# A change to a kernel

A Trainium2 kernel in raw Bass. Each change is traced through the code before it is run; then its result is given, and at the end why.

## The inputs

From the reference program:

~~~python
kernel_name = 'mk_dlrm_tower_d1_rec_r8_8ffcb0'
~~~

The reference program's inputs, by name, type and shape:

~~~text
dense_ctx: float32 [512, 16]
ids: int32 [512, 40]
tbl_0: float32 [1250, 16]
tbl_1: float32 [1250, 16]
tbl_2: float32 [125000, 16]
tbl_3: float32 [1250, 16]
tbl_4: float32 [1250, 16]
tbl_5: float32 [125000, 16]
tbl_6: float32 [12500, 16]
tbl_7: float32 [1000, 16]
tbl_8: float32 [1250, 16]
tbl_9: float32 [1250, 16]
tbl_10: float32 [1000, 16]
tbl_11: float32 [125000, 16]
tbl_12: float32 [125000, 16]
tbl_13: float32 [12500, 16]
tbl_14: float32 [12500, 16]
tbl_15: float32 [125000, 16]
tbl_16: float32 [1000, 16]
tbl_17: float32 [1250, 16]
tbl_18: float32 [12500, 16]
tbl_19: float32 [1250, 16]
tbl_20: float32 [1250, 16]
tbl_21: float32 [1000, 16]
tbl_22: float32 [1250, 16]
tbl_23: float32 [12500, 16]
tbl_24: float32 [1000, 16]
tbl_25: float32 [1250, 16]
tbl_26: float32 [125000, 16]
tbl_27: float32 [1000, 16]
tbl_28: float32 [1250, 16]
tbl_29: float32 [12500, 16]
tbl_30: float32 [125000, 16]
tbl_31: float32 [125000, 16]
tbl_32: float32 [1250, 16]
tbl_33: float32 [1250, 16]
tbl_34: float32 [1000, 16]
tbl_35: float32 [125000, 16]
tbl_36: float32 [125000, 16]
tbl_37: float32 [125000, 16]
tbl_38: float32 [125000, 16]
tbl_39: float32 [1250, 16]
W_top1: float32 [400, 512]
b_top1: float32 [512]
W_top2: float32 [512, 256]
b_top2: float32 [256]
W_top3: float32 [256, 1]
L0_rec_k0: float32 [128, 40, 40]
L0_rec_k1: float32 [128, 128, 40]
L0_rec_k2: float32 [128, 128, 40]
~~~

## The kernel

This version passes the check below.

~~~python
import concourse.bass as bass
from concourse import mybir
from contextlib import ExitStack
B, M, D, O = 512, 40, 16, 128
P = 128
BT = B // P
GROUP = 512
GPB = P * D // GROUP
TPG = GROUP // P
SB = P // D
NTILES = B * D // P
MT = 65
MH = M + 1
KD = M // 2 + 1
KC = 3
NC0 = KD // KC
PR = KC * M
ROLLS = M + KC * NC0 - 1
NR = 4
BANK = 512
MB = BANK // O
NCH = M // MB
YB = 5
OWNER = "ADADADADAD"
NA, ND = OWNER.count("A"), OWNER.count("D")
STT = ND * MB
FOLDS = NA - 2
MERGE = 3
CTX = 16
H1, H2 = 512, 256
XT_SLOT = 2
XT_AT = (28, 31, 34, 37)
XTOK_AT, PROD_AT, PROD_APART, L0_LAG = 3, 3, 4, 6
GATHER_TILES = 10
GATHER_EARLY = 11
MERGE_AT = (3, 3, 3)
G_AT = 9
def position(step):
    if step == "xtok":
        return XTOK_AT
    if step == "x1":
        return position(f"l0_{NC0 - 1}") + 1
    if step[:2] == "xt":
        return XT_AT[int(step[2:])]
    kind, c = step[:-1], int(step[-1])
    return int(PROD_AT + PROD_APART * c) + (L0_LAG if kind == "l0_" else 0)
def prep_steps(slot, last=False):
    if last and slot == GPB - 1:
        return []
    names = [f"xt{q}" for q in range(4)] * (slot in (-1, XT_SLOT) and not last)
    names += ["xtok"] + [f"{kind}{c}" for kind in ("prod", "l0_") for c in range(NC0)] + ["x1"]
    if slot == -1:
        return names
    return sorted(names, key=position)
def rank(c):
    return OWNER[:c + 1].count(OWNER[c])
def sel_use(u, slot, step):
    if slot < 0:
        return 4 if step == "xtok" else int(step[2:])
    if step == "xtok":
        return 5 + 8 * u + slot + 4 * (slot > XT_SLOT)
    return 5 + 8 * u + XT_SLOT + 1 + int(step[2:])
def chunk(u, slot, c):
    k = NC0 * (slot + 1) + c
    return GPB * NC0 * u + k, k % NR, GPB * NC0 // NR * u + k // NR
def build(nc, ids, tables, k0a, k0b, k1, k2, ctxT, w1, w1c, b1, w2, b2, w3, ident_in, mask_in, scratch, out):
    f32, f32r, i32 = mybir.dt.float32, mybir.dt.float32r, mybir.dt.int32
    ALU = mybir.AluOpType
    ACT = mybir.ActivationFunctionType
    AX = mybir.AxisListType
    ctx = ExitStack()
    where = {}
    with ctx:
        def sb(name, shape, dt=f32):
            t = ctx.enter_context(nc.sbuf_tensor(name, shape, dt))
            row = 4
            for n in shape[1:]:
                row *= n
            where[name] = nc.sbuf_base - -(-row // 32) * 32
            return t
        def over(home, name, shape, dt=f32, skip=0):
            return nc.alloc_sbuf_tensor_at(name, shape, dt, offset=where[home] + skip)
        def bank(name):
            return ctx.enter_context(nc.psum_tensor(name, [P, BANK], f32))
        def sem(name):
            return ctx.enter_context(nc.semaphore(name))
        idx = sb("idx", [P, BT, M], i32)
        idx_now = sb("idx_now", [P, M], i32)
        x0g = sb("x0g", [P, MT, D])
        XT = sb("XT", [MT, P * D])
        A3 = sb("A3", [P, GROUP])
        pairs = [sb(f"pairs{i}", [P, GROUP]) for i in range(NR)]
        x1hi = [sb(f"x1hi{i}", [P, GROUP], f32r) for i in range(2)]
        x1lo = [sb(f"x1lo{i}", [P, GROUP], f32r) for i in range(2)]
        xtok = [sb(f"xtok{i}", [P, TPG, M]) for i in range(2)]
        scaled = sb("scaled", [P, NA, BANK])
        fold = [sb(f"fold{i}", [P, BANK]) for i in range(2)]
        chain = [sb(f"chain{i}", [P, BANK]) for i in range(2)]
        x2 = [sb(f"x2_{i}", [P, O]) for i in range(2)]
        diag = [sb(f"diag{i}", [P, MH, SB]) for i in range(2)]
        G = sb("G", [P, MH, SB + B])
        z0 = sb("z0", [P, B])
        k1hi = sb("k1hi", [P, M * O], f32r)
        k1lo = sb("k1lo", [P, M * O], f32r)
        k2s = sb("k2s", [P, M, O])
        w0 = sb("w0", [PR, NC0 * O])
        ident = sb("ident", [P, P])
        mask = sb("mask", [P, SB])
        credit = sb("credit", [1, 8])
        w3s = sb("w3s", [P, H2 // P])
        b1s = sb("b1s", [P, H1 // P])
        b2s = sb("b2s", [P, H2 // P])
        k1raw = over("G", "k1raw", [P, NCH, BANK])
        w0a, w0b = (over("G", f"w0{n}", [PR, NC0 * O], skip=4 * (NCH * BANK + i * NC0 * O))
                    for i, n in enumerate(("a", "b")))
        w1s = [A3, pairs[0], pairs[1]]
        w1cs, ctxs = (over("XT", n, [CTX, H1], skip=4 * H1 * i) for i, n in enumerate(("w1cs", "ctxs")))
        z2 = over("XT", "z2", [P, B], skip=8 * H1)
        w2s = over("x0g", "w2s", [P, H1 // P, H2])
        h1 = scaled
        h2, ys = G[:, 0:2, 0:B], G[0:1, 2, 0:B]
        Y = [bank(f"Y{i}") for i in range(YB)]
        SEL = bank("SEL")
        X1 = bank("X1")
        GB = bank("GB")
        H = [SEL, Y[YB - 1]]
        s_idx, s_k1, s_const, s_w0, s_mlp, s_k2 = [sem(n) for n in (
            "idx_in", "k1_in", "const_in", "w0_in", "mlp_in", "k2_in")]
        s_gzero = sem("x0g_padded")
        s_gather, s_idxnow = sem("gathered"), sem("idx_ready")
        s_k1hi, s_k1lo, s_w0sum, s_dzero, s_dones = [sem(n) for n in (
            "k1hi_ready", "k1lo_ready", "w0_summed", "diag_zeroed", "diag_ones")]
        s_sel = sem("sel_filled")
        s_selE = sem("sel_emptied")
        s_scratch, s_a3 = sem("scratch_written"), sem("a3_in")
        s_roll = [sem(f"rolled_in{i}") for i in range(NR)]
        s_prod, s_l0 = sem("products_ready"), sem("l0_done")
        s_x1hi, s_x1lo, s_x1free = sem("x1_high_ready"), sem("x1_low_ready"), sem("x1_bank_free")
        s_y, s_yA = sem("y_filled"), sem("y_emptied_by_act")
        s_chain = sem("chain_steps")
        s_fold = sem("pool_folds")
        s_merge = sem("tile_sums_merged")
        s_diag, s_G, s_Gout = sem("diag_ready"), sem("g_filled"), sem("g_copied")
        s_z2, s_z2s, s_h1, s_h1s, s_h2, s_h2s, s_yy, s_ys, s_out = [sem(n) for n in (
            "z2_filled", "z2_ready", "h1_filled", "h1_ready", "h2_filled", "h2_ready", "out_filled",
            "out_ready", "stored")]
        block = ctx.enter_context(nc.Block())
        def over_b_tiles(eng, body):
            with eng.Fori(0, BT - 1) as u:
                body(u, False)
            body(BT - 1, True)
        def steps_at(slot, last, p):
            return [n for n in prep_steps(slot, last) if position(n) == p]
        def xtok_ready(u, slot):
            return sel_use(u, slot - 1, "xtok") + 1 if slot else 5 + 8 * u
        @block.sync
        def _(sp):
            sp.dma_start(idx[:, :, :], ids).then_inc(s_idx, 16)
            sp.dma_start(ident[:, :], ident_in).then_inc(s_const, 16)
            sp.dma_start(mask[:, :], mask_in).then_inc(s_const, 16)
            sp.dma_start(k1raw[:, :, :], k1.rearrange("h (c n) -> h c n", n=BANK)).then_inc(s_k1, 16)
            sp.dma_start(w0a[:, :], k0a).then_inc(s_w0, 16)
            sp.dma_start(w0b[:, :], k0b).then_inc(s_w0, 16)
            sp.dma_start(k2s[:, :, :], k2.rearrange("h (m o) -> h m o", o=O)).then_inc(s_k2, 16)
            sp.dma_start(w3s[:, :], w3).then_inc(s_mlp, 16)
            sp.dma_start(b1s[:, :], b1).then_inc(s_mlp, 16)
            sp.dma_start(b2s[:, :], b2).then_inc(s_mlp, 16)
            def write_scratch(t, transposed):
                sp.wait_ge(s_selE, transposed)
                for r in range(0, ROLLS, M):
                    rows = min(M, ROLLS - r)
                    sp.dma_start(scratch[r:r + rows, :], XT[0:rows, :]).then_inc(s_scratch, 16)
                sp.wait_ge(s_scratch, 32 * (t + 1))
            def read_scratch(u, slot):
                g = u * GPB + slot + 1
                def rows(first, step):
                    return bass.AP(scratch.tensor, first * P * D + (slot + 1) % GPB * GROUP,
                                   [[step * P * D, KC], [P * D, M], [1, GROUP]])
                if slot >= 0:
                    sp.wait_ge(s_prod, NC0 * g)
                sp.dma_start(A3[0:PR, :], rows(0, 0)).then_inc(s_a3, 16)
                for c in range(NC0):
                    n, buf, _ = chunk(u, slot, c)
                    if slot >= 0 or c >= NR:
                        sp.wait_ge(s_l0, n - NR + 1)
                    sp.dma_start(pairs[buf][0:PR, :], rows(KC * c, 1)).then_inc(s_roll[buf], 16)
            write_scratch(0, 4)
            read_scratch(0, -1)
            def body(u, last):
                for slot in range(GPB - last):
                    read_scratch(u, slot)
                    if slot == XT_SLOT and not last:
                        sp.wait_ge(s_a3, 16 * (GPB * u + slot + 2))
                        for buf in range(NR):
                            sp.wait_ge(s_roll[buf], 16 * (NC0 * (u + 1)))
                        write_scratch(u + 1, sel_use(u, slot, "xt3") + 1)
            for u in range(BT): body(u, u==BT-1)
            sp.wait_ge(s_x1free, BT * GPB)
            for k in range(3):
                sp.dma_start(w1s[k][:, :], w1[k * P:(k + 1) * P, :]).then_inc(s_mlp, 16)
            sp.dma_start(w1cs[:, :], w1c).then_inc(s_mlp, 16)
            sp.dma_start(ctxs[:, :], ctxT).then_inc(s_mlp, 16)
            sp.dma_start(w2s[:, :, :], w2.rearrange("(c p) n -> p c n", p=P)).then_inc(s_mlp, 16)
            sp.wait_ge(s_ys, 1)
            sp.dma_start(out, ys).then_inc(s_out, 16)
            sp.wait_ge(s_out, 16)
        @block.gpsimd
        def _(pool):
            def take_ids(t):
                nc.gpsimd.tensor_copy(idx_now[:, :], idx[:, t, :]).then_inc(s_idxnow, 1)
                pool.wait_ge(s_idxnow, t + 1)
            def gather(fields):
                for m in fields:
                    nc.gpsimd.indirect_dma_start(
                        x0g[:, m, :], None, tables[m],
                        bass.IndirectOffsetOnAxis(ap=idx_now[:, m:m + 1], axis=0)).then_inc(s_gather, 16)
            pool.wait_ge(s_idx, 16)
            take_ids(0)
            gather(range(M))
            for i in range(2):
                nc.gpsimd.memset(diag[i][:, :, :], 0.0).then_inc(s_dzero, 1)
            pool.wait_ge(s_dzero, 2)
            pool.wait_ge(s_const, 32)
            for i in range(2):
                nc.gpsimd.tensor_copy(diag[i][:, M, :], mask[:, :]).then_inc(s_dones, 1)
            pool.wait_ge(s_dones, 2)
            nc.gpsimd.memset(fold[1][:, :], 0.0).then_inc(s_fold, FOLDS)
            nc.gpsimd.memset(credit[:, 0:1], 0.0).then_inc(s_G, 1)
            nc.gpsimd.memset(credit[:, 1:2], 0.0).then_inc(s_diag, 1)
            pool.wait_ge(s_selE, 4)
            take_ids(1)
            gather(range(GATHER_EARLY))
            def body(u, gathers):
                for tile in range(GPB * TPG):
                    slot, j = tile // TPG, tile % TPG
                    T = u * (GPB * TPG) + tile
                    early = tile - (XT_SLOT + 1) * TPG
                    if gathers == 2 and early == 0:
                        pool.wait_ge(s_selE, sel_use(u, XT_SLOT, "xt3") + 1)
                        take_ids(u + 2)
                    pool.wait_ge(s_selE, xtok_ready(u, slot))
                    pool.wait_ge(s_G, T + 1)
                    nc.gpsimd.tensor_tensor(
                        diag[tile % 2][:, 0:M, :],
                        xtok[slot % 2][:, j, :].unsqueeze(2).to_broadcast([P, M, SB]),
                        mask[:, :].unsqueeze(1).to_broadcast([P, M, SB]), ALU.mult).then_inc(s_diag, 1)
                    sums = fold[tile % 2]
                    pool.wait_ge(s_merge, MERGE * T + 1)
                    for a in range(2, NA):
                        pool.wait_ge(s_yA, NA * (T + 1) + a + 1)
                        if a > 2:
                            pool.wait_ge(s_fold, FOLDS * (T + 1) + a - 2)
                        nc.gpsimd.tensor_tensor(sums[:, :], scaled[:, 1, :] if a == 2 else sums[:, :],
                                                scaled[:, a, :], ALU.add).then_inc(s_fold, 1)
                    if gathers and tile < GATHER_TILES:
                        late = M - GATHER_EARLY
                        gather(range(GATHER_EARLY + late * tile // GATHER_TILES,
                                     GATHER_EARLY + late * (tile + 1) // GATHER_TILES))
                    if gathers == 2 and early >= 0:
                        gather(range(GATHER_EARLY * early // TPG, GATHER_EARLY * (early + 1) // TPG))
            with pool.Fori(0, BT - 2) as u:
                body(u, 2)
            body(BT - 2, 1)
            body(BT - 1, 0)
        @block.scalar
        def _(act):
            def prep(step, u, slot):
                g, par = (u * GPB + slot + 1, (slot + 1) % 2) if slot >= 0 else (0, 0)
                if step == "xtok":
                    act.wait_ge(s_sel, sel_use(u, slot, step) + 1)
                    if slot >= 0:
                        act.wait_ge(s_chain, STT * (TPG * (g - 1) + 1))
                        act.wait_ge(s_diag, TPG * (g - 1) + 1)
                    nc.scalar.activation(xtok[par][:, :, :], SEL[:, 0:TPG * MT].rearrange(
                        "p (j r) -> p j r", r=MT)[:, :, 0:M], ACT.Copy).then_inc(s_selE, 1)
                elif step[:2] == "xt":
                    q = int(step[2:])
                    act.wait_ge(s_sel, sel_use(u, slot, step) + 1)
                    if slot >= 0:
                        act.wait_ge(s_scratch, 32 * (u + 1))
                    nc.scalar.activation(
                        XT[:, :].rearrange("p (b d) -> p d b", d=D)[:, 4 * q:4 * q + 4, :],
                        SEL[0:MT, :].rearrange("p (d b) -> p d b", b=P), ACT.Copy).then_inc(s_selE, 1)
                elif step == "x1":
                    act.wait_ge(s_l0, NC0 * (g + 1))
                    nc.scalar.activation(x1hi[par][:, :], X1[:, :], ACT.Copy).then_inc(s_x1hi, 1)
            def copy_G(T):
                act.wait_ge(s_G, T + 3)
                nc.scalar.activation(
                    G[:, :, bass.ds((T + 1) * SB, SB)],
                    GB[:, 0:MH * SB].rearrange("p (m b) -> p m b", b=SB), ACT.Copy).then_inc(s_Gout, 1)
            act.wait_ge(s_const, 32)
            act.wait_ge(s_k1, 16)
            for c in range(NCH):
                nc.scalar.activation(k1hi[:, c * BANK:(c + 1) * BANK], k1raw[:, c, :], ACT.Copy).then_inc(s_k1hi, 1)
            nc.scalar.activation(credit[:, 2:3], ident[0:1, 0:1], ACT.Copy).then_inc(s_yA, NA)
            nc.scalar.activation(credit[:, 3:4], ident[0:1, 0:1], ACT.Copy).then_inc(s_Gout, 1)
            for step in prep_steps(-1):
                prep(step, 0, -1)
            def body(u, last):
                for slot in range(GPB):
                    for p in range(TPG * NCH):
                        j, c = p // NCH, p % NCH
                        tile = slot * TPG + j
                        T = u * (GPB * TPG) + tile
                        if OWNER[c] == "A":
                            if rank(c) == 1:
                                act.wait_ge(s_chain, STT * T + MB)
                            else:
                                act.wait_ge(s_fold, FOLDS * T + max(rank(c) - 2, 1))
                            if rank(c) == 1:
                                act.wait_ge(s_selE, xtok_ready(u, slot))
                            act.wait_ge(s_y, NCH * T + c + 1)
                            for i in range(MB):
                                m = c * MB + i
                                ins = nc.scalar.activation(
                                    scaled[:, rank(c) - 1, i * O:(i + 1) * O],
                                    Y[(NCH * tile + c) % YB][:, i * O:(i + 1) * O], ACT.Copy,
                                    scale=xtok[slot % 2][:, j, m:m + 1])
                            ins.then_inc(s_yA, 1)
                        for step in steps_at(slot, last, p):
                            prep(step, u, slot)
                        if c == G_AT:
                            copy_G(T - 1)
            over_b_tiles(act, body)
            copy_G(NTILES - 1)
            act.wait_ge(s_z2, 1)
            nc.scalar.activation(z2[:, :], X1[:, :], ACT.Copy).then_inc(s_z2s, 1)
            act.wait_ge(s_mlp, 9 * 16)
            for i in range(H1 // P):
                act.wait_ge(s_h1, i + 1)
                nc.scalar.activation(h1[:, i, :], Y[i][:, :], ACT.Relu, bias=b1s[:, i:i + 1]).then_inc(s_h1s, 1)
            for i in range(H2 // P):
                act.wait_ge(s_h2, i + 1)
                nc.scalar.activation(h2[:, i, :], H[i][:, :], ACT.Relu, bias=b2s[:, i:i + 1]).then_inc(s_h2s, 1)
            act.wait_ge(s_yy, 1)
            nc.scalar.activation(ys, GB[0:1, :], ACT.Copy).then_inc(s_ys, 1)
        @block.vector
        def _(dve):
            def prep(step, u, slot):
                g, par = (u * GPB + slot + 1, (slot + 1) % 2) if slot >= 0 else (0, 0)
                if step[:4] == "prod":
                    _, buf, fills = chunk(u, slot, int(step[4:]))
                    dve.wait_ge(s_a3, 16 * (g + 1))
                    dve.wait_ge(s_roll[buf], 16 * (fills + 1))
                    nc.vector.tensor_tensor(pairs[buf][0:PR, :], pairs[buf][0:PR, :], A3[0:PR, :],
                                            ALU.mult).then_inc(s_prod, 1)
                elif step == "x1":
                    dve.wait_ge(s_x1hi, g + 1)
                    nc.vector.tensor_tensor(x1lo[par][:, :], X1[:, :], x1hi[par][:, :].bitcast(f32),
                                            ALU.subtract).then_inc(s_x1lo, 1)
                    nc.vector.tensor_reduce(z0[:, bass.ds(g * (GROUP // D), GROUP // D)],
                                            X1[:, :].rearrange("p (b d) -> p b d", d=D), AX.X,
                                            ALU.add).then_inc(s_x1free, 1)
            def merge(T, par, k):
                sums = chain[par]
                if k == 0:
                    dve.wait_ge(s_chain, STT * (T + 2))
                    dve.wait_ge(s_fold, FOLDS * (T + 2))
                    a, b, to = sums[:, :], fold[par][:, :], sums[:, :]
                else:
                    dve.wait_ge(s_merge, MERGE * (T + 2) + k)
                    n = BANK >> k
                    a, b = sums[:, 0:n], sums[:, n:2 * n]
                    to = sums[:, 0:n] if k < MERGE - 1 else x2[par][:, :]
                nc.vector.tensor_tensor(to, a, b, ALU.add).then_inc(s_merge, 1)
            nc.vector.memset(x0g[:, M:MT, :], 0.0).then_inc(s_gzero, 1)
            nc.vector.memset(chain[1][:, :], 0.0).then_inc(s_chain, STT)
            nc.vector.memset(credit[:, 4:5], 0.0).then_inc(s_merge, MERGE)
            dve.wait_ge(s_w0, 32)
            nc.vector.tensor_tensor(w0[:, :], w0a[:, :], w0b[:, :], ALU.add).then_inc(s_w0sum, 1)
            for c in range(NCH):
                dve.wait_ge(s_k1hi, c + 1)
                nc.vector.tensor_tensor(k1lo[:, c * BANK:(c + 1) * BANK], k1raw[:, c, :],
                                        k1hi[:, c * BANK:(c + 1) * BANK].bitcast(f32),
                                        ALU.subtract).then_inc(s_k1lo, 1)
            for step in prep_steps(-1):
                prep(step, 0, -1)
            def body(u, last):
                for slot in range(GPB):
                    for p in range(TPG * NCH):
                        j, c = p // NCH, p % NCH
                        tile = slot * TPG + j
                        T = u * (GPB * TPG) + tile
                        if OWNER[c] == "D":
                            if rank(c) == 1:
                                dve.wait_ge(s_selE, xtok_ready(u, slot))
                                dve.wait_ge(s_merge, MERGE * (T + 1))
                                dve.wait_ge(s_yA, NA * (T + 1) + 1)
                            dve.wait_ge(s_y, NCH * T + c + 1)
                            for i in range(MB):
                                m, n = c * MB + i, (rank(c) - 1) * MB + i
                                if n >= MB:
                                    dve.wait_ge(s_chain, STT * (T + 1) + n - MB + 1)
                                nc.vector.scalar_tensor_tensor(
                                    out=chain[tile % 2][:, i * O:(i + 1) * O], in0=Y[(NCH * tile + c) % YB][:, i * O:(i + 1) * O],
                                    scalar=xtok[slot % 2][:, j, m:m + 1],
                                    in1=chain[tile % 2][:, i * O:(i + 1) * O] if n >= MB else scaled[:, 0, i * O:(i + 1) * O],
                                    op0=ALU.mult, op1=ALU.add).then_inc(s_chain, 1)
                        for step in steps_at(slot, last, p):
                            prep(step, u, slot)
                        for k in range(MERGE):
                            if c == MERGE_AT[k]:
                                merge(T - 1, (tile - 1) % 2, k)
            over_b_tiles(dve, body)
            for k in range(MERGE):
                merge(NTILES - 1, (NTILES - 1) % 2, k)
        @block.tensor
        def _(pe):
            def prep(step, u, slot):
                g = u * GPB + slot + 1 if slot >= 0 else 0
                if step[:2] == "xt":
                    n = sel_use(u, slot, step)
                    if slot >= 0 or n:
                        pe.wait_ge(s_selE, n)
                if step == "xtok":
                    for j in range(TPG):
                        col = (slot + 1) % GPB * GROUP + j * P
                        ins = nc.tensor.transpose(SEL[:, j * MT:(j + 1) * MT], XT[:, col:col + P],
                                                  ident[0:MT, 0:MT])
                    ins.then_inc(s_sel, 1)
                elif step[:2] == "xt":
                    q, t = int(step[2:]), (u + 1 if slot >= 0 else 0)
                    if q == 0:
                        pe.wait_ge(s_gzero, 1)
                        pe.wait_ge(s_gather, 16 * M * (t + 1))
                    for i in range(4):
                        ins = nc.tensor.transpose(SEL[0:MT, i * P:(i + 1) * P], x0g[:, :, 4 * q + i],
                                                  ident[:, :])
                    ins.then_inc(s_sel, 1)
                elif step[:3] == "l0_":
                    c = int(step[3:])
                    n, buf, _ = chunk(u, slot, c)
                    if c == 0 and slot >= 0:
                        pe.wait_ge(s_x1free, g)
                    pe.wait_ge(s_prod, n + 1)
                    nc.tensor.matmul(X1[:, :], w0[:, c * O:(c + 1) * O], pairs[buf][0:PR, :],
                                     start=(c == 0), stop=(c == NC0 - 1)).then_inc(s_l0, 1)
            def make_G(T, buf):
                pe.wait_ge(s_merge, MERGE * (T + 3))
                pe.wait_ge(s_diag, T + 2)
                pe.wait_ge(s_Gout, T + 2)
                nc.tensor.matmul(GB[:, 0:MH * SB], x2[buf][:, :], diag[buf][:, :, :].rearrange(
                    "p m b -> p (m b)"), start=True, stop=True).then_inc(s_G, 1)
            pe.wait_ge(s_const, 32)
            pe.wait_ge(s_w0sum, 1)
            for step in prep_steps(-1):
                prep(step, 0, -1)
            def body(u, last):
                for slot in range(GPB):
                    pe.wait_ge(s_x1lo, u * GPB + slot + 1)
                    if slot == 0:
                        pe.wait_ge(s_k1lo, NCH)
                    hi, lo = x1hi[slot % 2], x1lo[slot % 2]
                    for p in range(TPG * NCH):
                        j, c = p // NCH, p % NCH
                        tile = slot * TPG + j
                        T = u * (GPB * TPG) + tile
                        Tf, cf = (T, c - YB) if c >= YB else (T - 1, c - YB + NCH)
                        if OWNER[cf] == "A":
                            pe.wait_ge(s_yA, NA * (Tf + 1) + rank(cf))
                        else:
                            pe.wait_ge(s_chain, STT * (Tf + 1) + MB * rank(cf))
                        y = Y[(NCH * tile + c) % YB][:, :]
                        tok, cols = slice(j * P, (j + 1) * P), slice(c * BANK, (c + 1) * BANK)
                        nc.tensor.matmul(y, hi[:, tok], k1lo[:, cols], start=True, stop=False)
                        nc.tensor.matmul(y, hi[:, tok], k1hi[:, cols], start=False, stop=False)
                        nc.tensor.matmul(y, lo[:, tok], k1hi[:, cols], start=False, stop=True).then_inc(s_y, 1)
                        for step in steps_at(slot, last, p):
                            prep(step, u, slot)
                        if c == G_AT:
                            make_G(T - 1, (tile - 1) % 2)
            over_b_tiles(pe, body)
            make_G(NTILES - 1, (NTILES - 1) % 2)
            pe.wait_ge(s_mlp, 9 * 16)
            pe.wait_ge(s_chain, STT * (NTILES + 1))
            pe.wait_ge(s_yA, NA * (NTILES + 1))
            pe.wait_ge(s_x1free, BT * GPB)
            for i in range(H1 // P):
                o = slice(i * P, (i + 1) * P)
                nc.tensor.matmul(Y[i][:, :], w1s[0][:, o], z0[:, :], start=True, stop=False)
                nc.tensor.matmul(Y[i][:, :], w1cs[:, o], ctxs[:, :], start=False, stop=False)
            pe.wait_ge(s_k2, 16)
            pe.wait_ge(s_Gout, NTILES + 2)
            for i in range(H1 // P):
                nc.tensor.matmul(Y[i][:, :], w1s[1][:, i * P:(i + 1) * P], G[:, M, SB:], start=False, stop=False)
            for m in range(M):
                ins = nc.tensor.matmul(X1[:, :], k2s[:, m, :], G[:, m, SB:], start=(m == 0), stop=(m == M - 1))
            ins.then_inc(s_z2, 1)
            pe.wait_ge(s_z2s, 1)
            for i in range(H1 // P):
                nc.tensor.matmul(Y[i][:, :], w1s[2][:, i * P:(i + 1) * P], z2[:, :], start=False,
                                 stop=True).then_inc(s_h1, 1)
            for k in range(H1 // P):
                pe.wait_ge(s_h1s, k + 1)
                for i in range(H2 // P):
                    ins = nc.tensor.matmul(H[i][:, :], w2s[:, k, i * P:(i + 1) * P], h1[:, k, :],
                                           start=(k == 0), stop=(k == H1 // P - 1))
                    if k == H1 // P - 1:
                        ins.then_inc(s_h2, 1)
            for k in range(H2 // P):
                pe.wait_ge(s_h2s, k + 1)
                ins = nc.tensor.matmul(GB[0:1, :], w3s[:, k:k + 1], h2[:, k, :], start=(k == 0),
                                       stop=(k == H2 // P - 1))
            ins.then_inc(s_yy, 1)
def constants():
    import numpy as np
    mask = (np.arange(P)[:, None] // D == np.arange(SB)[None, :]).astype(np.float32)
    return np.eye(P, dtype=np.float32), mask
def kernel(**inputs):
    import numpy as np
    import concourse.bacc as bacc
    from concourse.bass_utils import run_bass_kernel_spmd
    a = {n: np.asarray(v) for n, v in inputs.items()}
    k0 = a["L0_rec_k0"].transpose(1, 2, 0)
    h = np.arange(M)
    k0a = np.zeros((KC, M, NC0, O), np.float32)
    k0b = np.zeros((KC, M, NC0, O), np.float32)
    for k in range(KD):
        k0a[k % KC, :, k // KC] = k0[h, (h + k) % M]
        if 0 < k < KD - 1:
            k0b[k % KC, :, k // KC] = k0[(h + k) % M, h]
    ident, mask = constants()
    arrays = {
        "ids": a["ids"].reshape(BT, P, M).transpose(1, 0, 2),
        **{f"tbl_{m}": a[f"tbl_{m}"] for m in range(M)},
        "k0a": k0a.reshape(PR, NC0 * O), "k0b": k0b.reshape(PR, NC0 * O),
        "k1": a["L0_rec_k1"].transpose(1, 2, 0).reshape(O, M * O),
        "k2": a["L0_rec_k2"].transpose(1, 2, 0).reshape(O, M * O),
        "ctxT": a["dense_ctx"].T,
        "w1": a["W_top1"][:3 * P], "w1c": a["W_top1"][3 * P:], "b1": a["b_top1"].reshape(-1, P).T,
        "w2": a["W_top2"], "b2": a["b_top2"].reshape(-1, P).T, "w3": a["W_top3"].reshape(-1, P).T,
        "ident": ident, "mask": mask,
    }
    arrays = {n: np.ascontiguousarray(v) for n, v in arrays.items()}
    nc = bacc.Bacc("TRN2", target_bir_lowering=False, num_devices=1)
    ap = {n: nc.dram_tensor("in_" + n, v.shape, mybir.dt.from_np(v.dtype), kind="ExternalInput").ap()
          for n, v in arrays.items()}
    out = nc.dram_tensor("out", (1, B), mybir.dt.float32, kind="ExternalOutput").ap()
    scratch = nc.dram_tensor("scratch", (ROLLS, P * D), mybir.dt.float32, kind="Internal").ap()
    build(nc, ap["ids"], [ap[f"tbl_{m}"] for m in range(M)], ap["k0a"], ap["k0b"], ap["k1"], ap["k2"],
          ap["ctxT"], ap["w1"], ap["w1c"], ap["b1"], ap["w2"], ap["b2"], ap["w3"], ap["ident"],
          ap["mask"], scratch, out)
    r = run_bass_kernel_spmd(nc, [{"in_" + n: v for n, v in arrays.items()}], core_ids=[0])
    return r.results[0]["out"].reshape(B, 1)
~~~

## The check

Each version is built for the chip and then run in the instruction-level simulator with its race detector on. The run must end, and the outputs must be finite and agree with the reference within bounds. A version can fail by a data race, a semaphore race, a deadlock, NaN or inf, wrong values, a read of memory that it has not written, or a refusal by the build. The simulator fills memory that was never written with NaN and refuses most reads of bytes that still belong to an earlier tile. The race detector takes semaphore waits and drains, with what follows from them, as order. Queue order serves between TensorE's matmuls and transposes, except in the row-tile case below; on another engine it does not order a compute instruction's write after an earlier compute instruction's read, whatever the distance. It also counts as data races, when nothing orders them, two engines on one PSUM bank and 32-partition quadrant, reads included; two matmuls from different row tiles of one tiling mode into one bank and quadrant; and two Pool instructions in which different Q7 cores both read or both write the same 16 partitions, the cores being counted from each operand's start partition. A wait on an engine's compute instruction covers its earlier compute instructions. Most reads of SBUF or PSUM bytes last written under another tensor's name are refused, padding included.

## Change 1, to the kernel above

~~~diff
--- before.py
+++ after.py
@@ -3,13 +3,16 @@
 from contextlib import ExitStack
 B, M, D, O = 512, 40, 16, 128
 P = 128
-BT = B // P
 GROUP = 512
-GPB = P * D // GROUP
+GS = GROUP // D
+NG = B // GS
+FQ = P // GS
+GF = M // FQ
+GPB = 4
+BODIES = NG // GPB
 TPG = GROUP // P
 SB = P // D
 NTILES = B * D // P
-MT = 65
 MH = M + 1
 KD = M // 2 + 1
 KC = 3
@@ -28,11 +31,7 @@
 MERGE = 3
 CTX = 16
 H1, H2 = 512, 256
-XT_SLOT = 2
-XT_AT = (28, 31, 34, 37)
 XTOK_AT, PROD_AT, PROD_APART, L0_LAG = 3, 3, 4, 6
-GATHER_TILES = 10
-GATHER_EARLY = 11
 MERGE_AT = (3, 3, 3)
 G_AT = 9
 def position(step):
@@ -40,30 +39,17 @@
         return XTOK_AT
     if step == "x1":
         return position(f"l0_{NC0 - 1}") + 1
-    if step[:2] == "xt":
-        return XT_AT[int(step[2:])]
     kind, c = step[:-1], int(step[-1])
     return int(PROD_AT + PROD_APART * c) + (L0_LAG if kind == "l0_" else 0)
-def prep_steps(slot, last=False):
-    if last and slot == GPB - 1:
-        return []
-    names = [f"xt{q}" for q in range(4)] * (slot in (-1, XT_SLOT) and not last)
-    names += ["xtok"] + [f"{kind}{c}" for kind in ("prod", "l0_") for c in range(NC0)] + ["x1"]
-    if slot == -1:
-        return names
+def prep_steps():
+    names = ["xtok"] + [f"{kind}{c}" for kind in ("prod", "l0_") for c in range(NC0)] + ["x1"]
     return sorted(names, key=position)
 def rank(c):
     return OWNER[:c + 1].count(OWNER[c])
-def sel_use(u, slot, step):
-    if slot < 0:
-        return 4 if step == "xtok" else int(step[2:])
-    if step == "xtok":
-        return 5 + 8 * u + slot + 4 * (slot > XT_SLOT)
-    return 5 + 8 * u + XT_SLOT + 1 + int(step[2:])
 def chunk(u, slot, c):
     k = NC0 * (slot + 1) + c
     return GPB * NC0 * u + k, k % NR, GPB * NC0 // NR * u + k // NR
-def build(nc, ids, tables, k0a, k0b, k1, k2, ctxT, w1, w1c, b1, w2, b2, w3, ident_in, mask_in, scratch, out):
+def build(nc, ids, first_row, table, k0a, k0b, k1, k2, ctxT, w1, w1c, b1, w2, b2, w3, ident_in, mask_in, scratch, out):
     f32, f32r, i32 = mybir.dt.float32, mybir.dt.float32r, mybir.dt.int32
     ALU = mybir.AluOpType
     ACT = mybir.ActivationFunctionType
@@ -84,11 +70,11 @@
             return ctx.enter_context(nc.psum_tensor(name, [P, BANK], f32))
         def sem(name):
             return ctx.enter_context(nc.semaphore(name))
-        idx = sb("idx", [P, BT, M], i32)
-        idx_now = sb("idx_now", [P, M], i32)
-        x0g = sb("x0g", [P, MT, D])
-        XT = sb("XT", [MT, P * D])
-        A3 = sb("A3", [P, GROUP])
+        idx = sb("idx", [P, NG, GF], i32)
+        base = sb("base", [P, GF], i32)
+        rows_now = [sb(f"rows_now{i}", [P, GF], i32) for i in range(2)]
+        x0g = [sb(f"x0g{i}", [P, GF, D]) for i in range(2)]
+        A3 = [sb(f"A3_{i}", [P, GROUP]) for i in range(2)]
         pairs = [sb(f"pairs{i}", [P, GROUP]) for i in range(NR)]
         x1hi = [sb(f"x1hi{i}", [P, GROUP], f32r) for i in range(2)]
         x1lo = [sb(f"x1lo{i}", [P, GROUP], f32r) for i in range(2)]
@@ -113,10 +99,9 @@
         k1raw = over("G", "k1raw", [P, NCH, BANK])
         w0a, w0b = (over("G", f"w0{n}", [PR, NC0 * O], skip=4 * (NCH * BANK + i * NC0 * O))
                     for i, n in enumerate(("a", "b")))
-        w1s = [A3, pairs[0], pairs[1]]
-        w1cs, ctxs = (over("XT", n, [CTX, H1], skip=4 * H1 * i) for i, n in enumerate(("w1cs", "ctxs")))
-        z2 = over("XT", "z2", [P, B], skip=8 * H1)
-        w2s = over("x0g", "w2s", [P, H1 // P, H2])
+        w1s = pairs
+        w1cs, ctxs = A3[0][0:CTX, :], A3[1][0:CTX, :]
+        z2, w2s = pairs[3], sb("w2s", [P, H1 // P, H2])
         h1 = scaled
         h2, ys = G[:, 0:2, 0:B], G[0:1, 2, 0:B]
         Y = [bank(f"Y{i}") for i in range(YB)]
@@ -126,13 +111,12 @@
         H = [SEL, Y[YB - 1]]
         s_idx, s_k1, s_const, s_w0, s_mlp, s_k2 = [sem(n) for n in (
             "idx_in", "k1_in", "const_in", "w0_in", "mlp_in", "k2_in")]
-        s_gzero = sem("x0g_padded")
-        s_gather, s_idxnow = sem("gathered"), sem("idx_ready")
+        s_gather, s_rows = sem("gathered"), sem("rows_ready")
         s_k1hi, s_k1lo, s_w0sum, s_dzero, s_dones = [sem(n) for n in (
             "k1hi_ready", "k1lo_ready", "w0_summed", "diag_zeroed", "diag_ones")]
         s_sel = sem("sel_filled")
         s_selE = sem("sel_emptied")
-        s_scratch, s_a3 = sem("scratch_written"), sem("a3_in")
+        s_scratch, s_again, s_a3 = sem("scratch_written"), sem("scratch_repeated"), sem("a3_in")
         s_roll = [sem(f"rolled_in{i}") for i in range(NR)]
         s_prod, s_l0 = sem("products_ready"), sem("l0_done")
         s_x1hi, s_x1lo, s_x1free = sem("x1_high_ready"), sem("x1_low_ready"), sem("x1_bank_free")
@@ -145,17 +129,16 @@
             "z2_filled", "z2_ready", "h1_filled", "h1_ready", "h2_filled", "h2_ready", "out_filled",
             "out_ready", "stored")]
         block = ctx.enter_context(nc.Block())
-        def over_b_tiles(eng, body):
-            with eng.Fori(0, BT - 1) as u:
+        def over_groups(eng, body):
+            with eng.Fori(0, BODIES - 1) as u:
                 body(u, False)
-            body(BT - 1, True)
+            body(BODIES - 1, True)
         def steps_at(slot, last, p):
-            return [n for n in prep_steps(slot, last) if position(n) == p]
-        def xtok_ready(u, slot):
-            return sel_use(u, slot - 1, "xtok") + 1 if slot else 5 + 8 * u
+            return [] if last and slot == GPB - 1 else [n for n in prep_steps() if position(n) == p]
         @block.sync
         def _(sp):
             sp.dma_start(idx[:, :, :], ids).then_inc(s_idx, 16)
+            sp.dma_start(base[:, :], first_row).then_inc(s_idx, 16)
             sp.dma_start(ident[:, :], ident_in).then_inc(s_const, 16)
             sp.dma_start(mask[:, :], mask_in).then_inc(s_const, 16)
             sp.dma_start(k1raw[:, :, :], k1.rearrange("h (c n) -> h c n", n=BANK)).then_inc(s_k1, 16)
@@ -165,37 +148,30 @@
             sp.dma_start(w3s[:, :], w3).then_inc(s_mlp, 16)
             sp.dma_start(b1s[:, :], b1).then_inc(s_mlp, 16)
             sp.dma_start(b2s[:, :], b2).then_inc(s_mlp, 16)
-            def write_scratch(t, transposed):
-                sp.wait_ge(s_selE, transposed)
-                for r in range(0, ROLLS, M):
-                    rows = min(M, ROLLS - r)
-                    sp.dma_start(scratch[r:r + rows, :], XT[0:rows, :]).then_inc(s_scratch, 16)
-                sp.wait_ge(s_scratch, 32 * (t + 1))
-            def read_scratch(u, slot):
-                g = u * GPB + slot + 1
+            def spread(u, slot):
+                g, par = u * GPB + slot + 1, (slot + 1) % 2
                 def rows(first, step):
-                    return bass.AP(scratch.tensor, first * P * D + (slot + 1) % GPB * GROUP,
-                                   [[step * P * D, KC], [P * D, M], [1, GROUP]])
-                if slot >= 0:
-                    sp.wait_ge(s_prod, NC0 * g)
-                sp.dma_start(A3[0:PR, :], rows(0, 0)).then_inc(s_a3, 16)
+                    return bass.AP(scratch.tensor, (par * ROLLS + first) * GROUP,
+                                   [[step * GROUP, KC], [GROUP, M], [1, GROUP]])
+                sp.wait_ge(s_gather, 16 * GF * (g + 1))
+                for q in range(FQ):
+                    sp.dma_start(scratch[par, q * GF:(q + 1) * GF, :].rearrange("f (b d) -> b f d", d=D),
+                                 x0g[par][q * GS:(q + 1) * GS, :, :]).then_inc(s_scratch, 16)
+                sp.wait_ge(s_scratch, 16 * FQ * (g + 1))
+                sp.dma_start(scratch[par, M:ROLLS, :], scratch[par, 0:ROLLS - M, :]).then_inc(s_again, 16)
+                sp.wait_ge(s_again, 16 * (g + 1))
+                sp.dma_start(A3[par][0:PR, :], rows(0, 0)).then_inc(s_a3, 16)
                 for c in range(NC0):
                     n, buf, _ = chunk(u, slot, c)
                     if slot >= 0 or c >= NR:
                         sp.wait_ge(s_l0, n - NR + 1)
                     sp.dma_start(pairs[buf][0:PR, :], rows(KC * c, 1)).then_inc(s_roll[buf], 16)
-            write_scratch(0, 4)
-            read_scratch(0, -1)
+            spread(0, -1)
             def body(u, last):
                 for slot in range(GPB - last):
-                    read_scratch(u, slot)
-                    if slot == XT_SLOT and not last:
-                        sp.wait_ge(s_a3, 16 * (GPB * u + slot + 2))
-                        for buf in range(NR):
-                            sp.wait_ge(s_roll[buf], 16 * (NC0 * (u + 1)))
-                        write_scratch(u + 1, sel_use(u, slot, "xt3") + 1)
-            for u in range(BT): body(u, u==BT-1)
-            sp.wait_ge(s_x1free, BT * GPB)
+                    spread(u, slot)
+            over_groups(sp, body)
+            sp.wait_ge(s_x1free, NG)
             for k in range(3):
                 sp.dma_start(w1s[k][:, :], w1[k * P:(k + 1) * P, :]).then_inc(s_mlp, 16)
             sp.dma_start(w1cs[:, :], w1c).then_inc(s_mlp, 16)
@@ -206,17 +182,18 @@
             sp.wait_ge(s_out, 16)
         @block.gpsimd
         def _(pool):
-            def take_ids(t):
-                nc.gpsimd.tensor_copy(idx_now[:, :], idx[:, t, :]).then_inc(s_idxnow, 1)
-                pool.wait_ge(s_idxnow, t + 1)
-            def gather(fields):
-                for m in fields:
+            def take_rows(g, buf):
+                nc.gpsimd.tensor_tensor(rows_now[buf][:, :], idx[:, g, :], base[:, :], ALU.add).then_inc(s_rows, 1)
+                pool.wait_ge(s_rows, g + 1)
+            def gather(buf, fields):
+                for f in fields:
                     nc.gpsimd.indirect_dma_start(
-                        x0g[:, m, :], None, tables[m],
-                        bass.IndirectOffsetOnAxis(ap=idx_now[:, m:m + 1], axis=0)).then_inc(s_gather, 16)
-            pool.wait_ge(s_idx, 16)
-            take_ids(0)
-            gather(range(M))
+                        x0g[buf][:, f, :], None, table,
+                        bass.IndirectOffsetOnAxis(ap=rows_now[buf][:, f:f + 1], axis=0)).then_inc(s_gather, 16)
+            pool.wait_ge(s_idx, 32)
+            for g in range(2):
+                take_rows(g, g)
+                gather(g, range(GF))
             for i in range(2):
                 nc.gpsimd.memset(diag[i][:, :, :], 0.0).then_inc(s_dzero, 1)
             pool.wait_ge(s_dzero, 2)
@@ -227,18 +204,15 @@
             nc.gpsimd.memset(fold[1][:, :], 0.0).then_inc(s_fold, FOLDS)
             nc.gpsimd.memset(credit[:, 0:1], 0.0).then_inc(s_G, 1)
             nc.gpsimd.memset(credit[:, 1:2], 0.0).then_inc(s_diag, 1)
-            pool.wait_ge(s_selE, 4)
-            take_ids(1)
-            gather(range(GATHER_EARLY))
-            def body(u, gathers):
+            def body(u, last):
                 for tile in range(GPB * TPG):
                     slot, j = tile // TPG, tile % TPG
                     T = u * (GPB * TPG) + tile
-                    early = tile - (XT_SLOT + 1) * TPG
-                    if gathers == 2 and early == 0:
-                        pool.wait_ge(s_selE, sel_use(u, XT_SLOT, "xt3") + 1)
-                        take_ids(u + 2)
-                    pool.wait_ge(s_selE, xtok_ready(u, slot))
+                    gathers = not last or slot < GPB - 2
+                    if gathers and j == 0:
+                        pool.wait_ge(s_prod, NC0 * (u * GPB + slot + 1))
+                        take_rows(u * GPB + slot + 2, slot % 2)
+                    pool.wait_ge(s_selE, u * GPB + slot + 1)
                     pool.wait_ge(s_G, T + 1)
                     nc.gpsimd.tensor_tensor(
                         diag[tile % 2][:, 0:M, :],
@@ -252,35 +226,20 @@
                             pool.wait_ge(s_fold, FOLDS * (T + 1) + a - 2)
                         nc.gpsimd.tensor_tensor(sums[:, :], scaled[:, 1, :] if a == 2 else sums[:, :],
                                                 scaled[:, a, :], ALU.add).then_inc(s_fold, 1)
-                    if gathers and tile < GATHER_TILES:
-                        late = M - GATHER_EARLY
-                        gather(range(GATHER_EARLY + late * tile // GATHER_TILES,
-                                     GATHER_EARLY + late * (tile + 1) // GATHER_TILES))
-                    if gathers == 2 and early >= 0:
-                        gather(range(GATHER_EARLY * early // TPG, GATHER_EARLY * (early + 1) // TPG))
-            with pool.Fori(0, BT - 2) as u:
-                body(u, 2)
-            body(BT - 2, 1)
-            body(BT - 1, 0)
+                    if gathers:
+                        gather(slot % 2, range(GF * j // TPG, GF * (j + 1) // TPG))
+            over_groups(pool, body)
         @block.scalar
         def _(act):
             def prep(step, u, slot):
                 g, par = (u * GPB + slot + 1, (slot + 1) % 2) if slot >= 0 else (0, 0)
                 if step == "xtok":
-                    act.wait_ge(s_sel, sel_use(u, slot, step) + 1)
+                    act.wait_ge(s_sel, g + 1)
                     if slot >= 0:
                         act.wait_ge(s_chain, STT * (TPG * (g - 1) + 1))
                         act.wait_ge(s_diag, TPG * (g - 1) + 1)
-                    nc.scalar.activation(xtok[par][:, :, :], SEL[:, 0:TPG * MT].rearrange(
-                        "p (j r) -> p j r", r=MT)[:, :, 0:M], ACT.Copy).then_inc(s_selE, 1)
-                elif step[:2] == "xt":
-                    q = int(step[2:])
-                    act.wait_ge(s_sel, sel_use(u, slot, step) + 1)
-                    if slot >= 0:
-                        act.wait_ge(s_scratch, 32 * (u + 1))
-                    nc.scalar.activation(
-                        XT[:, :].rearrange("p (b d) -> p d b", d=D)[:, 4 * q:4 * q + 4, :],
-                        SEL[0:MT, :].rearrange("p (d b) -> p d b", b=P), ACT.Copy).then_inc(s_selE, 1)
+                    nc.scalar.activation(xtok[par][:, :, :], SEL[:, 0:TPG * PR].rearrange(
+                        "p (j r) -> p j r", r=PR)[:, :, 0:M], ACT.Copy).then_inc(s_selE, 1)
                 elif step == "x1":
                     act.wait_ge(s_l0, NC0 * (g + 1))
                     nc.scalar.activation(x1hi[par][:, :], X1[:, :], ACT.Copy).then_inc(s_x1hi, 1)
@@ -295,7 +254,7 @@
                 nc.scalar.activation(k1hi[:, c * BANK:(c + 1) * BANK], k1raw[:, c, :], ACT.Copy).then_inc(s_k1hi, 1)
             nc.scalar.activation(credit[:, 2:3], ident[0:1, 0:1], ACT.Copy).then_inc(s_yA, NA)
             nc.scalar.activation(credit[:, 3:4], ident[0:1, 0:1], ACT.Copy).then_inc(s_Gout, 1)
-            for step in prep_steps(-1):
+            for step in prep_steps():
                 prep(step, 0, -1)
             def body(u, last):
                 for slot in range(GPB):
@@ -309,7 +268,7 @@
                             else:
                                 act.wait_ge(s_fold, FOLDS * T + max(rank(c) - 2, 1))
                             if rank(c) == 1:
-                                act.wait_ge(s_selE, xtok_ready(u, slot))
+                                act.wait_ge(s_selE, u * GPB + slot + 1)
                             act.wait_ge(s_y, NCH * T + c + 1)
                             for i in range(MB):
                                 m = c * MB + i
@@ -322,7 +281,7 @@
                             prep(step, u, slot)
                         if c == G_AT:
                             copy_G(T - 1)
-            over_b_tiles(act, body)
+            over_groups(act, body)
             copy_G(NTILES - 1)
             act.wait_ge(s_z2, 1)
             nc.scalar.activation(z2[:, :], X1[:, :], ACT.Copy).then_inc(s_z2s, 1)
@@ -343,7 +302,7 @@
                     _, buf, fills = chunk(u, slot, int(step[4:]))
                     dve.wait_ge(s_a3, 16 * (g + 1))
                     dve.wait_ge(s_roll[buf], 16 * (fills + 1))
-                    nc.vector.tensor_tensor(pairs[buf][0:PR, :], pairs[buf][0:PR, :], A3[0:PR, :],
+                    nc.vector.tensor_tensor(pairs[buf][0:PR, :], pairs[buf][0:PR, :], A3[par][0:PR, :],
                                             ALU.mult).then_inc(s_prod, 1)
                 elif step == "x1":
                     dve.wait_ge(s_x1hi, g + 1)
@@ -364,7 +323,6 @@
                     a, b = sums[:, 0:n], sums[:, n:2 * n]
                     to = sums[:, 0:n] if k < MERGE - 1 else x2[par][:, :]
                 nc.vector.tensor_tensor(to, a, b, ALU.add).then_inc(s_merge, 1)
-            nc.vector.memset(x0g[:, M:MT, :], 0.0).then_inc(s_gzero, 1)
             nc.vector.memset(chain[1][:, :], 0.0).then_inc(s_chain, STT)
             nc.vector.memset(credit[:, 4:5], 0.0).then_inc(s_merge, MERGE)
             dve.wait_ge(s_w0, 32)
@@ -374,7 +332,7 @@
                 nc.vector.tensor_tensor(k1lo[:, c * BANK:(c + 1) * BANK], k1raw[:, c, :],
                                         k1hi[:, c * BANK:(c + 1) * BANK].bitcast(f32),
                                         ALU.subtract).then_inc(s_k1lo, 1)
-            for step in prep_steps(-1):
+            for step in prep_steps():
                 prep(step, 0, -1)
             def body(u, last):
                 for slot in range(GPB):
@@ -384,7 +342,7 @@
                         T = u * (GPB * TPG) + tile
                         if OWNER[c] == "D":
                             if rank(c) == 1:
-                                dve.wait_ge(s_selE, xtok_ready(u, slot))
+                                dve.wait_ge(s_selE, u * GPB + slot + 1)
                                 dve.wait_ge(s_merge, MERGE * (T + 1))
                                 dve.wait_ge(s_yA, NA * (T + 1) + 1)
                             dve.wait_ge(s_y, NCH * T + c + 1)
@@ -402,31 +360,20 @@
                         for k in range(MERGE):
                             if c == MERGE_AT[k]:
                                 merge(T - 1, (tile - 1) % 2, k)
-            over_b_tiles(dve, body)
+            over_groups(dve, body)
             for k in range(MERGE):
                 merge(NTILES - 1, (NTILES - 1) % 2, k)
         @block.tensor
         def _(pe):
             def prep(step, u, slot):
                 g = u * GPB + slot + 1 if slot >= 0 else 0
-                if step[:2] == "xt":
-                    n = sel_use(u, slot, step)
-                    if slot >= 0 or n:
-                        pe.wait_ge(s_selE, n)
                 if step == "xtok":
+                    pe.wait_ge(s_a3, 16 * (g + 1))
+                    if slot >= 0:
+                        pe.wait_ge(s_selE, g)
                     for j in range(TPG):
-                        col = (slot + 1) % GPB * GROUP + j * P
-                        ins = nc.tensor.transpose(SEL[:, j * MT:(j + 1) * MT], XT[:, col:col + P],
-                                                  ident[0:MT, 0:MT])
-                    ins.then_inc(s_sel, 1)
-                elif step[:2] == "xt":
-                    q, t = int(step[2:]), (u + 1 if slot >= 0 else 0)
-                    if q == 0:
-                        pe.wait_ge(s_gzero, 1)
-                        pe.wait_ge(s_gather, 16 * M * (t + 1))
-                    for i in range(4):
-                        ins = nc.tensor.transpose(SEL[0:MT, i * P:(i + 1) * P], x0g[:, :, 4 * q + i],
-                                                  ident[:, :])
+                        ins = nc.tensor.transpose(SEL[:, j * PR:(j + 1) * PR],
+                                                  A3[(slot + 1) % 2][0:PR, j * P:(j + 1) * P], ident[0:PR, 0:PR])
                     ins.then_inc(s_sel, 1)
                 elif step[:3] == "l0_":
                     c = int(step[3:])
@@ -444,7 +391,7 @@
                     "p m b -> p (m b)"), start=True, stop=True).then_inc(s_G, 1)
             pe.wait_ge(s_const, 32)
             pe.wait_ge(s_w0sum, 1)
-            for step in prep_steps(-1):
+            for step in prep_steps():
                 prep(step, 0, -1)
             def body(u, last):
                 for slot in range(GPB):
@@ -470,12 +417,12 @@
                             prep(step, u, slot)
                         if c == G_AT:
                             make_G(T - 1, (tile - 1) % 2)
-            over_b_tiles(pe, body)
+            over_groups(pe, body)
             make_G(NTILES - 1, (NTILES - 1) % 2)
             pe.wait_ge(s_mlp, 9 * 16)
             pe.wait_ge(s_chain, STT * (NTILES + 1))
             pe.wait_ge(s_yA, NA * (NTILES + 1))
-            pe.wait_ge(s_x1free, BT * GPB)
+            pe.wait_ge(s_x1free, NG)
             for i in range(H1 // P):
                 o = slice(i * P, (i + 1) * P)
                 nc.tensor.matmul(Y[i][:, :], w1s[0][:, o], z0[:, :], start=True, stop=False)
@@ -503,6 +450,10 @@
                 ins = nc.tensor.matmul(GB[0:1, :], w3s[:, k:k + 1], h2[:, k, :], start=(k == 0),
                                        stop=(k == H2 // P - 1))
             ins.then_inc(s_yy, 1)
+def first_rows(lengths):
+    import numpy as np
+    first = np.cumsum([0] + lengths[:-1]).astype(np.int32)
+    return np.repeat(first.reshape(FQ, 1, GF), GS, axis=1).reshape(P, GF)
 def constants():
     import numpy as np
     mask = (np.arange(P)[:, None] // D == np.arange(SB)[None, :]).astype(np.float32)
@@ -522,8 +473,9 @@
             k0b[k % KC, :, k // KC] = k0[(h + k) % M, h]
     ident, mask = constants()
     arrays = {
-        "ids": a["ids"].reshape(BT, P, M).transpose(1, 0, 2),
-        **{f"tbl_{m}": a[f"tbl_{m}"] for m in range(M)},
+        "ids": a["ids"].reshape(NG, GS, FQ, GF).transpose(2, 1, 0, 3).reshape(P, NG, GF),
+        "table": np.concatenate([a[f"tbl_{m}"] for m in range(M)]),
+        "first_row": first_rows([len(a[f"tbl_{m}"]) for m in range(M)]),
         "k0a": k0a.reshape(PR, NC0 * O), "k0b": k0b.reshape(PR, NC0 * O),
         "k1": a["L0_rec_k1"].transpose(1, 2, 0).reshape(O, M * O),
         "k2": a["L0_rec_k2"].transpose(1, 2, 0).reshape(O, M * O),
@@ -537,8 +489,8 @@
     ap = {n: nc.dram_tensor("in_" + n, v.shape, mybir.dt.from_np(v.dtype), kind="ExternalInput").ap()
           for n, v in arrays.items()}
     out = nc.dram_tensor("out", (1, B), mybir.dt.float32, kind="ExternalOutput").ap()
-    scratch = nc.dram_tensor("scratch", (ROLLS, P * D), mybir.dt.float32, kind="Internal").ap()
-    build(nc, ap["ids"], [ap[f"tbl_{m}"] for m in range(M)], ap["k0a"], ap["k0b"], ap["k1"], ap["k2"],
+    scratch = nc.dram_tensor("scratch", (2, ROLLS, GROUP), mybir.dt.float32, kind="Internal").ap()
+    build(nc, ap["ids"], ap["first_row"], ap["table"], ap["k0a"], ap["k0b"], ap["k1"], ap["k2"],
           ap["ctxT"], ap["w1"], ap["w1c"], ap["b1"], ap["w2"], ap["b2"], ap["w3"], ap["ident"],
           ap["mask"], scratch, out)
     r = run_bass_kernel_spmd(nc, [{"in_" + n: v for n, v in arrays.items()}], core_ids=[0])
~~~

### Trace

1. Hunks in order.
- Constants: `GS=32`, `NG=16`, `FQ=4`, `GF=10`, `GPB=4`, `BODIES=4`. `MT`, `XT_*`, `GATHER_*` and `sel_use` go.
- `prep_steps` loses the xt steps.
- SBUF: `idx` [128,16,10], `base`, two `rows_now`, two `x0g`, two `A3`. `XT` goes. `w1s`, `w1cs`, `ctxs` and `z2` sit on `pairs` and `A3`; `w2s` is its own tensor.
- Semaphores: `s_gzero` and `s_idxnow` go; `s_rows` and `s_again` come.
- SP: `spread` replaces `write_scratch` and `read_scratch`, now in a Fori.
- Pool: `take_rows`, gathers for two groups up front, then two groups ahead.
- ACT: xtok copy with stride `PR`, xt copies gone, new `s_selE` counts.
- DVE: products read `A3[par]`; the x0g memset goes.
- PE: xtok transposes read `A3`; xt transposes go.
- Host: concatenated table, `first_row`, reordered ids, scratch (2,60,512).

2. Layout. Partition q*32+b, column f holds field 10q+f of sample b. The ids transpose (2,1,0,3) gives exactly [FQ,GS,NG,GF], and `first_rows` repeats each quarter's offsets 32 times. Scratch row 10q+f takes `"f (b d) -> b f d"`, [32,10,16] on both sides. Rows 40..59 copy rows 0..19. The farthest roll reads 18+2+39=59, inside 60. The values agree.

3. Operands. The Pool add has int32 inputs and output, which the Trainium skill's GPSIMD page calls exact. Transposes: `A3` [120,128] against a 120x120 identity gives [128,120]; four need 480 columns of SEL's 512. ACT picks columns 0..39 of each 120, the first copy of the rows. Legal. Space shrinks: x0g 4160, XT 8192 and A3 2048 bytes become 1280, 4096 and w2s 4096.

4. Is `s_scratch` or `s_again` mixed? `spread` issues four writes and waits 64*(g+1), then one copy and waits 16*(g+1). Each wait covers everything issued so far, so the value has one meaning.

5. Is `s_a3` mixed? Before A3 of group g+1 is issued, SP has waited in group g's spread for `s_l0` at 7g+6-4+1 = 7g+3. Those matmuls waited for group g's products, which waited `s_a3` at 16(g+1). At most one A3 load is outstanding. The `s_roll[buf]` loads likewise wait for the l0 that consumed the earlier fill.

6. Does A3[par] get overwritten while PE or DVE reads it? At group g, SP already holds `s_l0` ≥ 7(g-1)+3. PE's xtok transposes of g-2 precede that matmul, and a wait on it covers the engine's earlier compute instructions. The products of g-2 also lie behind it. Ordered.

7. Is `s_gather` mixed? Pool start:
`for g in range(2): take_rows(g, g); gather(g, range(GF))`.
This issues 10 gathers into x0g0 and 10 into x0g1, each `.then_inc(s_gather, 16)`. The only wait between them is `s_rows` at 2, which concerns Pool's add. Total in flight: 320. SP's first spread does `sp.wait_ge(s_gather, 16 * GF * (g + 1))`, that is 160, then DMAs from x0g[0].
Which increments make 160? If gather 9 of group 0 lacks its last engines' completions while group 1's first gather has posted some, the sum can be 160 with x0g[0][:,9,:] not landed. The Trainium skill's DMA page says two in-flight DMAs sharing one semaphore do exactly this: later DMAs' early engine completions fill the count. It also says DMAs through one engine or queue are not ordered in their writes, so Pool's issue order does not close it.

8. Is it closed by another wait before the read? SP's instructions before the wait are the preload DMAs only; `s_idx` and `s_rows` say nothing about gathers. PE, DVE and ACT touch group 0 only after A3, which comes after this wait. No line closes it.

9. Middle trip, u=1, slot=1. Pool waits `s_prod` at 7*(4+1+1)=42, products of group 5, then issues gathers of group 7 into x0g[1]. That proves group 5's gathers were consumed, not that group 6's landed. SP waits 160*7=1120 for group 6, while up to 160 from group 7 can be in flight. The same ambiguity recurs. Last: in body 3, groups 14 and 15 are gathered at slots 0 and 1. The wait 2560 for group 15 covers all and is sound; that for 14 is not necessarily so.
In the version before, the wait was 16*40*(t+1), and the next tile's gathers began only after `s_selE` showed the transposes that had passed that wait. That separation left with the removed `pool.wait_ge(s_selE, 4)` and its loop counterpart.

10. Buffer reuse, otherwise. Gather of G+2 into x0g[G%2] waits for G's products, which follow SP's wait for the scratch writes that read x0g. `rows_now` has the same chain, resting on `s_gather`. Scratch[par] rewritten for g: g's gathers were issued after products of g-2, which waited every A3 and roll read of g-2. Order holds there.

11. SEL and xtok. PE waits `s_selE` at g before refilling; ACT waits `s_sel` at g+1. Group 4u+slot is ready at `s_selE` 4u+slot+1, as DVE, ACT and Pool use. The xtok reuse waits are unchanged.

12. Deadlock? Pool at slot 0, u=0 waits `s_prod` 7, reached in the prologue; SP's group 1 needs only gathers already issued. Gather pieces are 2,3,2,3, total 10 per group; groups 2..13 come from the Fori trips and 14,15 from the last. No cycle.

13. Tail. `s_mlp` gets 3+3+1+1+1=9 loads. They start after `s_x1free` 16, behind the last reads of pairs and A3. `z2` in pairs[3] is written after `s_z2`, behind all l0 matmuls. Fine.

14. Weighing. Values, shapes, space and progress hold. One fault stands from the first spread: the wait at 160 on `s_gather` can be met by different DMA increments. The unordered read of x0g[0] is its consequence, so the ambiguous wait is met first. The remaining doubt is whether the check treats same-queue gathers as completing in order. The forecast is a semaphore race.

Verdict before the run: it fails with a semaphore race (chance of passing: 14 in 100).

### Result

The version failed with a semaphore race.

~~~text
SemaphoreRace: SP (I-67) waits for semaphore $106 gathered >= 160, which can be met by Pool (I-362) (incremented it to 16), Pool (I-365) (incremented it to 32), Pool (I-368) (incremented it to 48), Pool (I-371) (incremented it to 64), Pool (I-374) (incremented it to 80), Pool (I-377) (incremented it to 96), Pool (I-380) (incremented it to 112), Pool (I-383) (incremented it to 128), Pool (I-386) (incremented it to 144), Pool (I-389) (incremented it to 160) and also by Pool (I-394) (incremented it to 176), Pool (I-397) (incremented it to 192), Pool (I-400) (incremented it to 208), Pool (I-403) (incremented it to 224), Pool (I-406) (incremented it to 240), Pool (I-409) (incremented it to 256), Pool (I-412) (incremented it to 272), Pool (I-415) (incremented it to 288), Pool (I-418) (incremented it to 304), Pool (I-421) (incremented it to 320): on hardware the wait may pass after either.
~~~

## Trying a fix

Step 7 of the trace found this fault. SP's wait is `gathered >= 160`; Pool I-362 to I-389 are group 0's ten gathers, raising the count to 160, and I-394 to I-421 are group 1's, reaching 320. Step 9 gives the loop form. Each `x0g` buffer needs its own count.

~~~diff
--- before.py
+++ after.py
@@ -112,5 +112,5 @@
         s_idx, s_k1, s_const, s_w0, s_mlp, s_k2 = [sem(n) for n in (
             "idx_in", "k1_in", "const_in", "w0_in", "mlp_in", "k2_in")]
-        s_gather, s_rows = sem("gathered"), sem("rows_ready")
+        s_gather, s_rows = [sem(f"gathered{i}") for i in range(2)], sem("rows_ready")
         s_k1hi, s_k1lo, s_w0sum, s_dzero, s_dones = [sem(n) for n in (
             "k1hi_ready", "k1lo_ready", "w0_summed", "diag_zeroed", "diag_ones")]
@@ -154,5 +154,5 @@
                     return bass.AP(scratch.tensor, (par * ROLLS + first) * GROUP,
                                    [[step * GROUP, KC], [GROUP, M], [1, GROUP]])
-                sp.wait_ge(s_gather, 16 * GF * (g + 1))
+                sp.wait_ge(s_gather[par], 16 * GF * (GPB // 2 * u + (slot + 1) // 2 + 1))
                 for q in range(FQ):
                     sp.dma_start(scratch[par, q * GF:(q + 1) * GF, :].rearrange("f (b d) -> b f d", d=D),
@@ -190,5 +190,5 @@
                     nc.gpsimd.indirect_dma_start(
                         x0g[buf][:, f, :], None, table,
-                        bass.IndirectOffsetOnAxis(ap=rows_now[buf][:, f:f + 1], axis=0)).then_inc(s_gather, 16)
+                        bass.IndirectOffsetOnAxis(ap=rows_now[buf][:, f:f + 1], axis=0)).then_inc(s_gather[buf], 16)
             pool.wait_ge(s_idx, 32)
             for g in range(2):
~~~

Each buffer's gathers now have their own count. Group g is the (g//2+1)-th fill of its buffer, so SP waits 160 for groups 0 and 1, and 1280 for 14 and 15. Gathers of g+2 follow Pool's wait for the products of g, which lie behind SP's wait for g, so no increment is ambiguous. One semaphore is added. The risk is a fault hidden elsewhere in the new loop or layout; the other chains recount cleanly, so a pass is likely. Chance of passing: 86 in 100.

The patched version passed the check.

The run confirms that one count per `x0g` buffer removes the semaphore race; the patched version was not run on a chip. The patch cures the fault: 160 on `gathered0` can be met by group 0's gathers alone, because group 2's are issued behind SP's wait. It adds no wait, keeps both groups' gathers in flight and gives up nothing of the change but one more semaphore. No other place needs mending.

## Why change 1 failed

The message's rule decides the case, and the Trainium skill's DMA page gives the same one: when DMAs in flight share a semaphore, the later one's early engine completions can fill the count. Before the change, `pool.wait_ge(s_selE, 4)` and its loop counterpart kept the next tile's gathers behind the wait.

By that page a chip is exposed too: SP may copy rows of `x0g[0]` that have not landed into `scratch`. No chip run shows it.

The trace in hindsight. The forecast was right, and by the real cause. Steps 7 and 8 decided it, and they hold. Step 9 recounts correctly: Pool's wait at 42 covers groups 0 to 5, while SP's wait for group 6 is 1120 with group 7 possibly in flight. The message names only the first wait, so this repeat was not shown by a run of its own. Step 9 also names what protected the earlier kernel.

One sentence in step 13 is too wide, without effect on the verdict: of the nine `s_mlp` loads only six start after `s_x1free` reaches 16, while those of `w3s`, `b1s` and `b2s` are issued among the preloads.

The doubt in step 14, whether gathers on one queue count as completing in order, is settled by the message: the check does not count them so. The pass of the patched version supports the closures in steps 2 to 6 and 10 to 13 for the simulator.

To carry over. When a change lets a second buffer's DMAs be issued before the consumer has passed its wait for the first, check whether both increment one semaphore: an intermediate count does not show which landed. One semaphore per in-flight buffer removes the ambiguity, provided that the buffer's next increments are ordered after the earlier wait or after the increments which that wait counts. A wait for the full count of everything in flight is sound too.
